# A change to a kernel

A Trainium2 kernel in raw Bass. Each change is traced through the code before it is run; then its result is given, and at the end why.

## The inputs

From the reference program:

~~~python
kernel_name = 'mk_adaln_attn_ffn_d1_seqx_r8_0cfcb1'
~~~

The reference program's inputs, by name, type and shape:

~~~text
x: float32 [8, 128, 128]
cond_1024: float32 [8, 128]
L0_cond_Wx: float32 [128, 128]
L0_cond_Wh: float32 [128, 128]
L0_cond_b: float32 [128]
L0_attn_latent_w: float32 [128, 36]
L0_attn_latent_b: float32 [36]
L0_attn_Wd_w: float32 [16, 128, 36]
L0_attn_Wd_b: float32 [16, 36]
L0_attn_out_w: float32 [576, 128]
L0_attn_out_b: float32 [128]
L0_cond2_conv_b: float32 [128]
L0_cond2_Wp: float32 [128, 128]
L0_cond2_bp: float32 [128]
L0_cond2_Ws: float32 [128, 64]
L0_cond2_bs: float32 [64]
L0_cond2_A_log: float32 [64]
L0_cond2_dt_log: float32 [64]
L0_cond2_Wo: float32 [64, 128]
L0_cond2_bo: float32 [128]
L0_ffn_Wqkv: float32 [6, 128, 3072]
L0_ffn_q_scale: float32 [6, 64]
L0_ffn_k_scale: float32 [6, 64]
L0_ffn_Wo: float32 [6, 1024, 128]
L0_ffn_ln_g: float32 [6, 128]
L0_ffn_ln_b: float32 [6, 128]
L0_ffn_W1: float32 [6, 128, 682]
L0_ffn_b1: float32 [6, 682]
L0_ffn_W2: float32 [6, 341, 128]
L0_ffn_b2: float32 [6, 128]
~~~

## The kernel

This version passes the check below. Parts that the changes do not touch are left out, as marked.

~~~python
from contextlib import ExitStack
import concourse.bass as bass
import numpy as np
from concourse import mybir
ALU = mybir.AluOpType
ACT = mybir.ActivationFunctionType
AX_X = mybir.AxisListType.X
F32 = mybir.dt.float32
BF16 = mybir.dt.bfloat16
F32R = mybir.dt.float32r
I32 = mybir.dt.int32
P = 128
NB = 8
T = 128
D = 128
MASKED = -1e30
AH, AL = 16, 36
ODD = 64
SN = 64
DEPTH, FH, FD, WIN = 6, 16, 64, 32
INNER = FH * FD
FI = 341
FI_CUTS = [(0, 128), (128, 256), (256, FI)]
HALF = FD // 2
UNITS = DEPTH * NB
PV_CUTS = [(0, 6), (6, 11), (11, 16)]
BANK = 512
TANH_CLAMP = 7.99881172180175781
SMALL_SQ = float(np.float32(0.0004) * np.float32(0.0004))
TANH_N = (-2.76076847742355e-16, 2.00018790482477e-13, -8.60467152213735e-11, 5.12229709037114e-08,
          1.48572235717979e-05, 6.37261928875436e-04, 4.89352455891786e-03)
TANH_Q = (1.19825839466702e-06, 1.18534705686654e-04, 2.26843463243900e-03, 4.89352518554385e-03)
BLOCKS = (TANH_N[0:4], TANH_N[3:7], TANH_Q)
CLEAR = ((0, 0, 0), (0, 2, 5), (0, 3, 8))
UPPER = -4096
REST_BANKS_H, REST_BANKS_X = (2, 3), (4, 6)
SUM_BANKS_X = REST_BANKS_H
OWN_BANKS = (5, 7)
Q_TERMS = 7
OFFSET = 12.0
UNROLL = 4
RING = 4
def constants():
    half = np.arange(0, FD, 2, dtype=np.float32)
# ... lines 45 to 49 left out
    scale = (base[None, :] ** power[:, None]).astype(np.float32)
# ... lines 51 to 58 left out
    return {
# ... lines 60 to 63 left out
        "masks": np.stack([np.tile(causal, (1, 4)), np.tile(window, (1, 4))], 1).astype(np.float32),
    }
def parts_of(c, mask):
    c = np.float32(c)
    upper = (c.view(np.int32) & np.int32(mask)).view(np.float32)
    return float(upper), float(c - upper)
def heads_of(tile, n, d=FD):
    return tile.rearrange("p (h d) -> p h d", d=d)
def program(nc, A, out):
    ctx = ExitStack()
    with ctx:
        def sb(name, shape, dt=F32):
            return ctx.enter_context(nc.sbuf_tensor(name, shape, dt))
        def sem(name):
            return ctx.enter_context(nc.semaphore(name))
        bank = ctx.enter_context(nc.psum_tensor("bank", [P, 8, BANK], F32))
        eye = sb("eye", [P, P])
# ... lines 81 to 88 left out
        wh = sb("wh", [D, D])
# ... lines 90 to 120 left out
        X = sb("X", [P, NB, D])
        with nc.sbuf_tensor("diag_h", [P, 2, NB, D], F32R) as diag_h, nc.sbuf_tensor(
# ... lines 123 to 169 left out
        part = sb("part", [P, 2, NB])
        own_at = [0, 0]
        def own(which, *shape):
            size, at = int(np.prod(shape)), own_at[which]
            own_at[which] = at + size
            flat = bank[:, OWN_BANKS[which], at:at + size]
            if len(shape) == 1:
                return flat
            names = "abc"[:len(shape)]
            return flat.rearrange("p (%s) -> p %s" % (" ".join(names), " ".join(names)),
                                  **dict(zip(names[1:], shape[1:])))
        pre = own(0, NB)
        offset = sb("offset", [P, 2])
        offset16 = sb("offset16", [1, D + BANK], BF16)
        signs = sb("signs", [P, 2])
# ... lines 185 to 206 left out
        diag = [tile[:] for tile in diag_tiles]
        tri = [tile[:] for tile in (qT, kT)]
# ... lines 209 to 212 left out
        adds = [qkv_w[:, n, :].rearrange("p (n i c) -> p n i c", n=NB, c=3) for n in range(2)]
        bias_at = [tile[:, :, D - 1, 2] for tile in adds]
        chain = [qkv_w[:, n, :].rearrange("p (n i) -> p n i", n=NB) for n in range(2)]
        ring = nc.dram_tensor('diag_ring', (RING, P, 2, NB, D), F32, kind='Internal').ap()
# ... lines 217 to 235 left out
        split_h = sem("split_h")
        x_split = sem("x_split")
        guess_placed = sem("guess_placed_h")
        minus_placed = [sem("minus_placed_h%d" % half) for half in range(2)]
        diag_upper_h = sem("diag_upper_h")
        diag_lower_h = [sem("diag_lower_h%d" % half) for half in range(2)]
# ... lines 242 to 248 left out
        x_scanned = sem("x_scanned")
# ... lines 250 to 253 left out
        sum_ready = [sem("sum_h"), sem("sum_x")]
# ... lines 255 to 258 left out
        diff_ready = sem("diff_h")
        rest_ready = [sem("rest_h"), sem("rest_x")]
        rest_placed = [sem("rest_placed_h"), sem("rest_placed_x")]
# ... lines 262 to 335 left out
        LAYER_LOADS = 7 * 16
        IN_CONST, IN_ATT, IN_GATE = 8 * 16, 11 * 16, 8 * 16
        block = ctx.enter_context(nc.Block())
        def slots(eng, units, stages, slot):
            def run(i):
                slot(i, i % 2, *(0 <= i - n < units for n in range(stages)), i < units - 1)
            for i in range(4):
                run(i)
            with eng.Fori(2, units // 2 - 1) as pair:
                slot(2 * pair, 0, *[True] * stages, True)
                slot(2 * pair + 1, 1, *[True] * stages, True)
            for i in range(units - 2, units + stages - 1):
                run(i)
        def value(eng, x):
            return x if isinstance(x, int) else eng.snap(x)
        def place(eng, unit):
            return value(eng, unit % NB), value(eng, unit // NB), value(eng, (unit // NB) % 2)
        def one(tile, n):
            return tile[:, n] if isinstance(n, int) else tile[:, bass.ds(n, 1)].rearrange(
                "p a n -> p (a n)")
        def column(name):
            return A[name].rearrange("(p a) -> p a", a=1)
        def over_rows(ap, n):
            return ap.rearrange("(a n) -> a n", a=1).to_broadcast([P, n])
# ... lines 360 to 398 left out
                def row(name):
                    return A[name][bass.ds(layer, 1)]
# ... lines 401 to 410 left out
            def send_diagonals_x(step, slot):
                for d in range(2):
                    src = x_part[d][:, step, :] if isinstance(step, int) else x_part[d][:, bass.ds(step, 1), :].rearrange(
                        "p a n -> p (a n)")
                    dst = bass.AP(ring.tensor, (slot * P * 2 + d) * NB * D, [[2 * NB * D + 1, P], [D, NB], [1, 1]])
                    sp.dma_start(dst, src.unsqueeze(2), allow_slow_non_contiguous=True).then_inc(diag_x_sent, 16)
            def bring_diagonals_x(slot, half):
                rows = slice(4 * half, 4 * half + 4)
                sp.dma_start(diag[1][:, :, rows, :].bitcast(F32), ring[slot][:, :, rows, :]).then_inc(diag_x_ready[half], 16)
            def clear_ring(slot):
                for d in range(2):
                    sp.dma_start(ring[slot][:, d], o_fin[:]).then_inc(ring_clear, 16)
# ... lines 423 to 462 left out
        def _(pool):
# ... lines 464 to 470 left out
            pool.memset(signs[:, 0:1], 1.0)
            pool.memset(signs[:, 1:2], -1.0).then_inc(rnn_const, 1)
            pool.wait_ge(rnn_const, 1)
            for block_, series in enumerate(BLOCKS):
                if block_ != 1:
                    pool.memset(f_add[:, :, block_, 0:1], series[0])
                for r in range(3):
# ... lines 478 to 481 left out
                    pool.memset(rest_seq[:, 3 * block_ + r::9, 3:4], c_low)
            pool.memset(guess_x[:, :, 0:1], OFFSET).then_inc(rnn_const, 1)
            pool.memset(wd[:], 0.0)
            pool.memset(latw[:], 0.0)
# ... lines 486 to 507 left out
            def triangle(n, src, half, done):
                rows = slice(4 * half, 4 * half + 4)
                pool.tensor_tensor(tri[n][:, rows, :], upto[:].unsqueeze(1).to_broadcast([P, 4, D]),
                                   src[:, rows].unsqueeze(2).to_broadcast([P, 4, D]), ALU.mult).then_inc(done, 1)
            def place_sums_x(half, count):
                rows = slice(4 * half, 4 * half + 4)
                src = guess_x[:, rows, 1:]
                pool.wait_ge(guessed, count)
                pool.tensor_tensor(adds[1][:, rows, :, 1], src,
                                   offset[:, 0:1].unsqueeze(2).to_broadcast([P, 4, D]), ALU.add)
                pool.tensor_scalar(adds[1][:, rows, 0:D - 1, 2], src[:, :, 0:D - 1], -1.0, OFFSET, ALU.mult, ALU.add).then_inc(
                    sum_placed[1], 1)
            def diagonal(n, d, half, values, done):
                rows = slice(4 * half, 4 * half + 4)
                pool.tensor_tensor(diag[n][:, d, rows, :], eye[:].unsqueeze(1).to_broadcast([P, 4, D]),
                                   values.unsqueeze(2).to_broadcast([P, 4, D]), ALU.mult).then_inc(done, 1)
            def minus_h(count):
                pool.wait_ge(guess_placed, count)
                pool.tensor_tensor(adds[0][:, 0:4, 0:D - 1, 2], adds[0][:, 0:4, 0:D - 1, 1],
                                   signs[:, 1:2].unsqueeze(2).to_broadcast([P, 4, D - 1]), ALU.mult).then_inc(minus_placed[0], 1)
            def at_step(m):
                return xT[:, bass.ds(m, 1), :].rearrange("p a n -> p (a n)")
            pool.wait_ge(in_x, 64)
            pool.tensor_scalar(minus_eye, eye[:], -1.0, None, ALU.mult).then_inc(rnn_const, 1)
            pool.wait_ge(xT_sb, 2)
            for half in range(2):
# ... lines 534 to 538 left out
            with pool.Fori(0, T) as t:
                this, two = value(pool, t + 1), value(pool, 2 * t)
                counts = [value(pool, two + n) for n in (1, 2, 3, 4)]
                pool.wait_ge(h_static, this)
                triangle(0, h_now[:], 1, tri_h_second)
                pool.wait_ge(split_h, this)
                diagonal(0, 0, 0, part[:, 0, 0:4], diag_upper_h)
                diagonal(0, 1, 0, part[:, 1, 0:4], diag_lower_h[0])
                diagonal(0, 0, 1, part[:, 0, 4:8], diag_upper_h)
                pool.tensor_copy(hT[:, bass.ds(t, 1), :].rearrange("p a n -> p (a n)"), h_now[:]).then_inc(h_ready, 1)
                minus_h(counts[0])
                later = at_step(value(pool, t + 2))
                for half in range(2):
                    pool.wait_ge(sum_ready[1], counts[2 + half])
                    triangle(1, later, half, tri_x)
                pool.wait_ge(x_scanned, this)
                place_sums_x(0, counts[2])
                place_sums_x(1, counts[3])
# ... lines 557 to 560 left out
            pool.tensor_tensor(x_tok[:], x_tok[:], outb[:].unsqueeze(1).to_broadcast([P, NB, D]),
                               ALU.add).then_inc(pool_up, 1)
            def keep(i, par, new, mid, old, ahead):
                if mid:
                    pool.wait_ge(a_x1, value(pool, i))
                    pool.tensor_copy(one(X1, value(pool, i - 1)), x1s[:, 1 - par, :]).then_inc(a_kept, 1)
            slots(pool, NB, 3, keep)
            def slot(i, par, new, score, mid, old, ahead):
                def link(ins, semaphore, count):
                    ins.then_inc(semaphore, 1)
                    pool.wait_ge(semaphore, count)
                i = value(pool, i)
                def chunk(c):
# ... lines 574 to 576 left out
                    o, c_, s_ = (r.rearrange("p (h s d) -> p h s d", s=2, d=HALF)
                                 for r in (qk[:, c, :], rot_c[:, c % 2, :], rot_s[:, c % 2, :]))
                    pool.tensor_tensor(o, c_, s_[:, :, ::-1, :], ALU.add).then_inc(rot_sum, 1)
                    heads_summed = value(pool, four + (c + 1))
                    pool.wait_ge(pool_up, 1)
# ... lines 582 to 589 left out
                def norm():
                    half = place(pool, i - 2)[2]
                    pool.wait_ge(var_ready, i - 1)
                    link(pool.tensor_tensor(rstd[:, 0:1], mv[:, 1:2], eps[:], ALU.add), ln_link, i - 1)
                    pool.tensor_tensor(rstd[:, 1:2], rstd[:, 0:1], halfs[:, 0:1], ALU.pow).then_inc(rstd_ready, 1)
                    pool.tensor_tensor(xmb[:, par, :], xm[:, par, :], one(b2, half), ALU.add).then_inc(xmb_ready, 1)
                if new:
                    twelve = value(pool, 12 * i)
# ... lines 598 to 603 left out
        @block.scalar
        def _(act):
            act.wait_ge(xT_pe, 2)
            act.copy(xT[:, 0:T, 4:8].rearrange("c t b -> c b t"), heads_of(bank[:, 1, :], 4, T)).then_inc(xT_sb, 1)
            act.wait_ge(bp_pe, 1)
            act.activation(bpc[:], bank[:, 3, 0:1], ACT.Identity, bias=bp[:], scale=1.0).then_inc(bpc_ready, 1)
            def lower_h():
                for n in range(4, 8):
                    ins = act.activation(diag[0][:, 1, n, :], eye[:], ACT.Copy, scale=part[:, 1, n:n + 1])
                ins.then_inc(diag_lower_h[1], 1)
            def triangle_mid():
                for n in (2, 3):
                    ins = act.activation(tri[0][:, n, :], upto[:], ACT.Copy, scale=h_now[:, n:n + 1])
                ins.then_inc(tri_h_mid, 1)
            def take_sums_x(half, count):
                sums_ = bank[:, SUM_BANKS_X[half], :]
                act.wait_ge(sum_ready[1], count)
                act.activation(guess_x[:, 4 * half:4 * half + 4, 1:], sums_.rearrange("p (n k) -> p n k", k=D),
                               ACT.Identity, bias=offset[:, 1:2], scale=1.0).then_inc(guessed, 1)
                act.activation(bank[:, REST_BANKS_X[half], :], sums_, ACT.Identity, bias=offset[:, 0:1],
                               scale=-1.0).then_inc(less_guess, 1)
            def place_guess_h(half, count):
                act.wait_ge(sum_ready[0], count)
                act.activation(adds[0][:, 4 * half:4 * half + 4, :, 1], bank[:, half, :].rearrange("p (n k) -> p n k", k=D),
                               ACT.Identity, bias=offset[:, 0:1], scale=1.0).then_inc(guess_placed, 1)
            def less_guess_of_h():
                act.activation(bank[:, REST_BANKS_H[1], :], bank[:, 1, :], ACT.Identity, bias=offset[:, 1:2],
                               scale=-1.0).then_inc(less_guess_h, 1)
            def place_minus_h():
                act.activation(adds[0][:, 4:8, 0:D - 1, 2],
                               bank[:, 1, :].rearrange("p (n k) -> p n k", k=D)[:, :, 0:D - 1], ACT.Identity,
                               bias=offset[:, 1:2], scale=-1.0).then_inc(minus_placed[1], 1)
            def place_rests_x(half, count):
                act.wait_ge(rest_ready[1], count)
                act.copy(adds[1][:, 4 * half:4 * half + 4, :, 0],
                         bank[:, REST_BANKS_X[half], :].rearrange("p (n i) -> p n i", i=D)).then_inc(rest_placed[1], 1)
            def place_rests_h(half, count):
                act.wait_ge(rest_ready[0], count)
                for m in range(2):
                    rows = slice(4 * half + 2 * m, 4 * half + 2 * m + 2)
                    act.copy(adds[0][:, rows, :, 0],
                             bank[:, REST_BANKS_H[half], 2 * m * D:2 * m * D + 2 * D].rearrange(
                                 "p (n i) -> p n i", i=D)).then_inc(rest_placed[0], 1)
            act.wait_ge(in_x, 64)
            act.wait_ge(rnn_const, 2)
# ... lines 649 to 654 left out
            with act.Fori(0, T) as t:
                this, two = value(act, t + 1), value(act, 2 * t)
                counts = [value(act, two + n) for n in (1, 2, 3, 4)]
                act.wait_ge(h_static, this)
                triangle_mid()
                act.wait_ge(less_guess, counts[1])
                place_guess_h(0, counts[0])
                place_guess_h(1, counts[1])
                less_guess_of_h()
                act.wait_ge(split_h, this)
                lower_h()
                place_rests_h(0, counts[0])
                place_minus_h()
                place_rests_h(1, counts[1])
                act.wait_ge(sum_placed[1], counts[1])
                act.wait_ge(rest_placed[1], counts[1])
                take_sums_x(0, counts[2])
                take_sums_x(1, counts[3])
                act.wait_ge(x_scanned, this)
                place_rests_x(0, counts[2])
                place_rests_x(1, counts[3])
            def latent(i, par, new, mid, old, ahead):
# ... lines 677 to 679 left out
                def exp(n, sub):
                    act.wait_ge(a_sub, sub)
                    act.activation(prob[:, 1024 * n:1024 * n + 1024], prob[:, 1024 * n:1024 * n + 1024], ACT.Exp,
                                   scale=float(D // AH) ** -0.5).then_inc(a_exp, 1)
                def probs(c):
                    act.wait_ge(a_pT, four + (c - 3))
                    act.copy(probT[:, 4 * c:4 * c + 4, :], heads_of(bank[:, 4 + c % 2, :], 4, T)).then_inc(a_pTe, 1)
                if new:
                    act.wait_ge(a_kv, i + 1)
                    act.activation(kvT[:, par, :], bank[0:ODD + AL, 7, 0:T], ACT.Identity, bias=latb[:],
                                   scale=1.0).then_inc(a_kvT, 1)
                if mid:
                    exp(1, two)
# ... lines 693 to 706 left out
                if old:
# ... lines 708 to 711 left out
                    act.activation(one(gate_c, b), bank[SN:2 * SN, 0, 0:T], ACT.Tanh, bias=bpc[SN:2 * SN, :],
                                   scale=1.0).then_inc(g_pre, 1)
                if mid:
                    act.wait_ge(a_zT, two - 1)
# ... lines 716 to 724 left out
            act.wait_ge(g_a, 1)
            act.activation(gate_e[:], gate_e[:], ACT.Exp, scale=-1.0).then_inc(g_a, 1)
            act.wait_ge(g_a, 2)
            act.activation(gate_e[:], gate_e[:], ACT.Ln, bias=1.0).then_inc(g_a, 1)
            def bring(unit, par):
                act.wait_ge(x_ready, unit + 1)
                act.copy(xs[:, par, :], one(X, place(act, unit)[0])).then_inc(xs_ready, 1)
            def shifted(unit, par):
                act.wait_ge(xT_ready, unit + 1)
                act.copy(xsT[0:64, par, :], bank[0:64, 4, 0:T])
                act.copy(xsT[64:128, par, 1:T], bank[64:128, 4, 0:T - 1]).then_inc(xsT_ready, 1)
# ... lines 736 to 739 left out
                def square(c):
                    act.wait_ge(qkv_ready, value(act, 6 * i) + (c + 1))
                    if c >= 2 or score:
                        act.wait_ge(ss_ready, four + (c - 1))
                    act.activation(sq[:, c % 2, :], bank[:, c % 2, :], ACT.Square).then_inc(sq_ready, 1)
                def values(c):
                    act.wait_ge(qkv_ready, value(act, 6 * i) + (c + 5))
                    if mid:
                        act.wait_ge(pv_ready, 3 * i - 3)
                    act.copy(v_aug[:, par, 8 * c:8 * c + 8, 0:FD], heads_of(bank[:, c, :], 8)).then_inc(v_ready, 1)
                def exp(n, sub):
                    act.wait_ge(s_sub, sub)
                    act.activation(prob[:, 1024 * n:1024 * n + 1024], prob[:, 1024 * n:1024 * n + 1024], ACT.Exp,
                                   scale=8.0).then_inc(s_exp, 1)
                def probs(c):
                    act.wait_ge(pT_ready, four + (c - 7))
                    act.copy(probT[:, 4 * c:4 * c + 4, :], heads_of(bank[:, 4 + c % 2, :], 4, T)).then_inc(pT_copied, 1)
                def turned(c):
                    act.wait_ge(qkT_ready, four + (c - 3))
                    dst = (qT, kT)[c % 2]
                    h = 4 * (c // 2)
                    act.copy(dst[:, h:h + 4, :], heads_of(bank[:, 4 + c % 2, :], 4, T)).then_inc(qkT_copied, 1)
# ... lines 762 to 813 left out
            shifted(0, 0)
            act.copy(warm[:], eye[:, 0:2]).then_inc(warm_ready, 1)
            act.wait_ge(warm_ready, 1)
            slots(act, UNITS, 4, slot)
        @block.vector
        def _(dve):
# ... lines 820 to 837 left out
            count = [0]
            def step(ins):
                count[0] += 1
                ins.then_inc(rnn_op, 1)
                return count[0]
            def after(n):
                dve.wait_ge(rnn_op, n)
            def upper(dst, src):
                return step(dve.tensor_scalar(dst.bitcast(I32), src.bitcast(I32), UPPER, None, ALU.bitwise_and))
            def tt(dst, a, b, op):
                return step(dve.tensor_tensor(dst, a, b, op))
            def open_step(this):
                dve.wait_ge(h_made, this)
                dve.tensor_copy(h_now[:], h_own).then_inc(h_static, 1)
                dve.tensor_tensor(tri[0][:, 0:2, :], upto[:].unsqueeze(1).to_broadcast([P, 2, D]),
                                  h_own[:, 0:2].unsqueeze(2).to_broadcast([P, 2, D]), ALU.mult).then_inc(tri_h_first, 1)
                n_u = upper(part[:, 0, :], h_own)
                after(n_u)
                dve.tensor_tensor(part[:, 1, :], h_own, part[:, 0, :], ALU.subtract).then_inc(split_h, 1)
            def difference_h(half, count):
                sums_ = bank[:, half, :].rearrange("p (n k) -> p n k", k=D)
                dst = bank[:, REST_BANKS_H[half], :].rearrange("p (n k) -> p n k", k=D)
                placed = adds[0][:, 4 * half:4 * half + 4, :, 1]
                dve.wait_ge(guess_placed, count)
                dve.tensor_scalar(dst[:, :, 0:1], sums_[:, :, 0:1], -1.0, OFFSET, ALU.mult, ALU.add)
                dve.scalar_tensor_tensor(out=dst[:, :, 1:], in0=sums_[:, :, 0:D - 1], scalar=-OFFSET, in1=placed[:, :, 1:],
                                         op0=ALU.add, op1=ALU.subtract).then_inc(diff_ready, 1)
            def fold(n, a, b):
                return dve.tensor_reduce((pre, bias_at[0])[n][:, a:b], chain[n][:, a:b, :], AX_X, ALU.add)
            def placed_x(halves):
                dve.wait_ge(rest_placed[1], halves)
                dve.wait_ge(sum_placed[1], halves)
            def products(dst, a, b):
                return tt(dst, a.unsqueeze(3).to_broadcast([P, a.shape[1], 2, 2]),
                          b.unsqueeze(2).to_broadcast([P, a.shape[1], 2, 2]), ALU.mult)
            def tanh():
# ... lines 874 to 936 left out
                dve.tensor_tensor_scan(
                    q_trace.rearrange("p n k -> p (n k)"), q_keep.rearrange("p n k -> p (n k)"),
                    q_seq[:].rearrange("p n k -> p (n k)"), 0.0, ALU.mult, ALU.add).then_inc(h_made, 1)
            dve.wait_ge(rnn_const, 2)
            dve.wait_ge(in_x, 64)
            dve.wait_ge(in_rnn, 48)
            for n, w in enumerate((wh, wx)):
                w_upper = w_tmp[:, n, :]
                after(upper(w_upper, w[:]))
                dve.tensor_copy(w_part[:, n, 0], w_upper)
                dve.tensor_tensor(w_part[:, n, 1], w[:], w_upper, ALU.subtract).then_inc(w_split, 1)
            dve.wait_ge(xT_sb, 2)
            after(upper(x_part[0], xT[:, 0:T, :]))
            dve.tensor_tensor(x_part[1], xT[:, 0:T, :], x_part[0], ALU.subtract).then_inc(x_split, 1)
            dve.tensor_copy(bias_at[1], rnn_b[:].to_broadcast([P, NB])).then_inc(x_split, 1)
            open_step(1)
            with dve.Fori(0, T // UNROLL) as turn:
                count[0] = 0
                dve.sem_clear(rnn_op)
                for u in range(UNROLL):
                    t = UNROLL * turn + u
                    this, two = value(dve, t + 1), value(dve, 2 * t)
                    counts = [value(dve, two + n) for n in (1, 2, 3, 4)]
                    quarters = [value(dve, 4 * t + n) for n in (1, 2, 3, 4)]
                    def placed_h(m):
                        dve.wait_ge(rest_placed[0], quarters[m])
                        if m % 2 == 0:
                            dve.wait_ge(minus_placed[m // 2], this)
                    placed_x(counts[0])
                    n_x = step(fold(1, 0, 4))
                    difference_h(0, counts[0])
                    placed_x(counts[1])
                    fold(1, 4, 8).then_inc(x_scanned, 1)
                    after(n_x)
                    for m in range(4):
                        placed_h(m)
                        if m == 2:
                            dve.wait_ge(x_scanned, this)
                        n_h = step(fold(0, 2 * m, 2 * m + 2))
                    after(n_h)
                    tanh()
                    open_step(value(dve, t + 2))
            def maxima(n, ready, done_max, done_sub, count):
                scores = bank[:, 2:4, :].rearrange("p a (h t) -> p (a h) t", t=T)
                dve.wait_ge(ready, count + 1)
                dve.tensor_reduce(mx[:, n, :], scores, AX_X, ALU.max).then_inc(done_max, 1)
                dve.wait_ge(done_max, count + 1)
                dve.tensor_tensor(prob[:, 1024 * n:1024 * n + 1024].rearrange("p (h t) -> p h t", t=T), scores,
                                  mx[:, n, :].unsqueeze(2).to_broadcast([P, 8, T]), ALU.subtract).then_inc(done_sub, 1)
            def latent(i, par, new, mid, old, ahead):
                i = value(dve, i)
                if new:
                    for c in (0, 1):
                        dve.wait_ge(a_q, 2 * i + (c + 1))
                        dve.tensor_tensor(qT[0:ODD + AL, 4 * c:4 * c + 4, :], heads_of(bank[0:ODD + AL, c, :], 4, T),
                                          wdb[:, 4 * c:4 * c + 4].unsqueeze(2).to_broadcast([ODD + AL, 4, T]),
                                          ALU.add).then_inc(a_qT, 1)
                    maxima(0, a_s, a_mx, a_sub, 2 * i)
                if mid:
# ... lines 996 to 1006 left out
                if mid:
                    j = value(dve, i - 1)
                    dve.wait_ge(a_o, i)
                    if not (isinstance(i, int) and i < 3):
                        dve.wait_ge(a_kept, i - 2)
                    dve.tensor_tensor(x1s[:, 1 - par, :], bank[:, 6, 0:D], one(x_tok, j), ALU.add).then_inc(a_x1, 1)
            dve.wait_ge(in_att, IN_ATT)
            dve.wait_ge(pool_up, 3)
            slots(dve, NB, 3, latent)
            last = [0]
            def link(ins):
                last[0] += 1
                ins.then_inc(g_v, 1)
                dve.wait_ge(g_v, last[0])
# ... lines 1021 to 1039 left out
            def slot(i, par, new, score, mid, old, ahead):
# ... lines 1041 to 1045 left out
                def rotate(c):
                    head = heads_of(bank[:, c % 2, :], 8)
                    dve.wait_ge(sq_ready, four + (c + 1))
                    if c >= 2 or score:
                        dve.wait_ge(rot_sum, twelve + (3 * c - 5))
                    for n, dst in ((0, rot_c), (1, rot_s)):
                        table = rope_l[:, bass.ds(layer, 1), 2 * (c % 2) + n, :]
                        ins = dve.tensor_tensor(heads_of(dst[:, c % 2, :], 8), head, table.to_broadcast([P, 8, FD]),
                                                ALU.mult)
                    ins.then_inc(rot_ready, 1)
                    dve.tensor_reduce(ss[:, c, :], heads_of(sq[:, c % 2, :], 8), AX_X, ALU.add).then_inc(ss_ready, 1)
                def normalise(c):
                    a, b = PV_CUTS[c]
                    o = bank[:, 6 + c % 2, 0:(b - a) * (FD + 1)].rearrange("p (h d) -> p h d", d=FD + 1)
                    rd = rden[:, a:b]
                    three = 3 * i + (c - 5)
                    dve.wait_ge(pv_ready, three)
                    dve.reciprocal(rd, o[:, :, FD]).then_inc(pv_den, 1)
                    dve.wait_ge(pv_den, three)
                    dve.tensor_tensor(heads_of(att[:, a * FD:b * FD], b - a), o[:, :, 0:FD],
                                      rd.unsqueeze(2).to_broadcast([P, b - a, FD]), ALU.mult).then_inc(att_ready, 1)
# ... lines 1067 to 1081 left out
                if old:
# ... lines 1083 to 1085 left out
                    dve.wait_ge(hg_ready, count)
                    dve.tensor_tensor(gate_in[:], bank[:, 7, 0:FI], bias[:, FI:2 * FI], ALU.add).then_inc(gate_ready, 1)
                    dve.wait_ge(hg_ready, count + 1)
                    dve.tensor_tensor(bank[:, 6, 0:FI], bank[:, 6, 0:FI], bias[:, 0:FI], ALU.add).then_inc(val_ready, 1)
                if old:
                    dve.wait_ge(val_ready, i - 2)
                    dve.wait_ge(gelu_ready, i - 2)
                    dve.tensor_tensor(hg[:], bank[:, 6, 0:FI], gate_g[:], ALU.mult).then_inc(mul_ready, 1)
                if mid:
                    mine = xm[:, par, :]
                    dve.wait_ge(o_ready, i - 1)
                    dve.tensor_tensor(mine, bank[:, 6, 0:D], one(X, place(dve, i - 2)[0]), ALU.add).then_inc(xm_ready, 1)
                    dve.wait_ge(sh_ready, i - 1)
                    dve.bn_stats(stats[:, 0, :], mine[:, 0:64])
# ... lines 1100 to 1104 left out
                if old:
                    dve.wait_ge(y_ready, i - 2)
                    dve.wait_ge(xmb_ready, i - 2)
                    dve.tensor_tensor(one(X, batch_k), bank[:, 7, 0:D], xmb[:, 1 - par, :], ALU.add).then_inc(x_ready, 1)
                if mid:
                    dve.wait_ge(rstd_ready, i - 1)
# ... lines 1111 to 1115 left out
            dve.wait_ge(x_ready, NB + UNITS)
            dve.tensor_tensor(o_fin[:], X[:], X1[:], ALU.add).then_inc(fin_ready, 1)
        @block.tensor
        def _(pe):
            pe.wait_ge(in_x, 64)
            for half in range(2):
                for b in range(4):
                    ins = pe.transpose(bank[:, half, b * T:(b + 1) * T], x_tok[:, 4 * half + b, :], eye[:])
                ins.then_inc(xT_pe, 1)
            pe.transpose(bank[:, 2, 0:NB], cond[:], eye[0:NB, 0:NB]).then_inc(cond_pe, 1)
            pe.wait_ge(in_const, IN_CONST)
            pe.matmul(bank[:, 3, 0:1], wp[:], conv_b[:], start=True, stop=True).then_inc(bp_pe, 1)
            def times(dst, n, w, d, a, b):
                return pe.matmul(dst, w_part[:, n, w], diag[n][:, d, a:b, :].rearrange("p n k -> p (n k)"),
                                 start=False, stop=True, skip_group_check=True)
            def sums_x(half, count):
                pe.wait_ge(tri_x, count)
                pe.matmul(bank[:, SUM_BANKS_X[half], :], wx[:], tri[1][:, 4 * half:4 * half + 4, :].rearrange("p n k -> p (n k)"),
                          start=True, stop=True).then_inc(sum_ready[1], 1)
            def offset_h():
                for half in range(2):
                    pe.matmul(bank[:, half, :], offset16[:, 0:D], offset16[:, D:], start=True, stop=True,
                              skip_group_check=True)
            def sums_h(half, a, b):
                return pe.matmul(bank[:, half, (a - 4 * half) * D:(b - 4 * half) * D], wh[:],
                                 tri[0][:, a:b, :].rearrange("p n k -> p (n k)"), start=False, stop=True,
                                 skip_group_check=True)
            def rests_x(half, count, landed):
                a, b = 4 * half, 4 * half + 4
                at = bank[:, REST_BANKS_X[half], :]
                rows = at.rearrange("p (n k) -> p n k", k=D)
                pe.wait_ge(guessed, count)
                pe.wait_ge(less_guess, count)
                pe.matmul(rows, eye[:], guess_x[:, a:b, 0:D], start=False, stop=True, skip_group_check=True)
                pe.wait_ge(diag_x_ready[half], landed)
                for d in range(2):
                    for w in range(2):
                        ins = times(at, 1, w, d, a, b)
                ins.then_inc(rest_ready[1], 1)
# ... lines 1155 to 1160 left out
                ins = pe.matmul(bank[:, bnk, :], eye[:], x_tok[:, 0:4, :].rearrange("p n k -> p (n k)"), start=True, stop=True)
            ins.then_inc(banks_begun, 1)
            sums_x(0, 1)
            sums_x(1, 2)
            rests_x(0, 1, 16)
            rests_x(1, 2, 16)
            offset_h()
            with pe.Fori(0, T) as t:
                this, two = value(pe, t + 1), value(pe, 2 * t)
                counts = [value(pe, two + n) for n in (1, 2, 3, 4)]
                landed = value(pe, 16 * t + 32)
                quarters = [value(pe, 4 * t + n) for n in (2, 4)]
                pe.wait_ge(tri_h_first, this)
                sums_h(0, 0, 2)
                pe.wait_ge(tri_h_mid, this)
                sums_h(0, 2, 4).then_inc(sum_ready[0], 1)
                pe.wait_ge(tri_h_second, this)
                sums_h(1, 4, 8).then_inc(sum_ready[0], 1)
                for half in range(2):
                    if half == 0:
                        pe.wait_ge(diff_ready, this)
                    else:
                        pe.wait_ge(guess_placed, counts[1])
                        pe.wait_ge(less_guess_h, this)
                        pe.matmul(bank[:, REST_BANKS_H[1], :].rearrange("p (n k) -> p n k", k=D)[:, :, 1:], eye[:],
                                  adds[0][:, 4:8, 0:D - 1, 1], start=False, stop=True, skip_group_check=True)
                    for d, made, count in ((0, diag_upper_h, counts[half]), (1, diag_lower_h[half], this)):
                        pe.wait_ge(made, count)
                        for w in range(2):
                            ins = times(bank[:, REST_BANKS_H[half], :], 0, w, d, 4 * half, 4 * half + 4)
                    ins.then_inc(rest_ready[0], 1)
                for half in range(2):
                    pe.wait_ge(rest_placed[0], quarters[half])
                    sums_x(half, counts[2 + half])
                for half in range(2):
                    rests_x(half, counts[2 + half], landed)
                pe.wait_ge(minus_placed[1], this)
                offset_h()
            def transposed(dst, src, cols, n, done):
                for m in range(n):
                    ins = pe.transpose(dst[:, m * T:(m + 1) * T], src[:, cols + m * P:cols + (m + 1) * P], eye[:])
                ins.then_inc(done, 1)
            def prob_block(h):
                return 1024 * (h // 8) + 512 * (h % 2) + P * (h % 8 // 2)
            def probs_transposed(c, done):
                for m in range(4):
                    at = prob_block(4 * c + m)
                    ins = pe.transpose(bank[:, 4 + c % 2, m * T:(m + 1) * T], prob[:, at:at + P], eye[:])
                ins.then_inc(done, 1)
            def mask(which):
                for bnk in (2, 3):
                    pe.matmul(bank[:, bnk, :], eye16[:], masks[:, which, :], start=True, stop=True)
            def scores(n, q, k, width, done):
                for m in range(4):
                    for odd in (0, 1):
                        rows = slice(64 * odd, 64 * odd + width)
                        ins = pe.matmul(bank[:, 2 + odd, m * T:(m + 1) * T], q[rows, 4 * n + m, :], k(rows, 4 * n + m),
                                        start=False, stop=True, skip_group_check=True)
                ins.then_inc(done, 1)
            def latent(i, par, new, mid, old, ahead):
# ... lines 1221 to 1224 left out
                def probs(c):
                    pe.wait_ge(a_exp, two + (c // 2 - 1))
                    if c >= 2:
                        pe.wait_ge(a_pTe, four + (c - 5))
                    elif old:
                        pe.wait_ge(a_zTe, two + (c - 3))
                    probs_transposed(c, a_pT)
                def all_scores(n):
                    if n == 1 or mid:
                        pe.wait_ge(a_sub, two + n)
                    mask(0)
                    pe.wait_ge(a_qT, two + (n + 1))
                    scores(n, qT, lambda rows, m: kvT[rows, par, :], AL, a_s)
                if new:
                    hb = hT[:, 1:, bass.ds(i, 1)].rearrange("c t a -> c (t a)")
                    if mid and not old:
                        pe.wait_ge(a_kna, i)
                    pe.matmul(bank[0:ODD + AL, 7, 0:T], latw[:], hb, start=True, stop=True).then_inc(a_kv, 1)
                    for c in (0, 1):
                        if mid:
# ... lines 1245 to 1251 left out
                    pe.wait_ge(a_kvT, i + 1)
                    pe.transpose(bank[:, 7, T:T + ODD + AL], kvT[:, par, :], eye[0:ODD + AL, 0:ODD + AL]).then_inc(
                        a_kn, 1)
                if mid:
# ... lines 1256 to 1315 left out
            def turn(unit, par):
                pe.wait_ge(xs_ready, unit + 1)
                pe.transpose(bank[:, 4, 0:T], xs[:, par, :], eye[:]).then_inc(xT_ready, 1)
# ... lines 1319 to 1328 left out
                def project(c):
                    at = (0, INNER, BANK, INNER + BANK, 2 * INNER, 2 * INNER + BANK)[c]
                    if c >= 2:
                        pe.wait_ge(rot_ready, four + (c - 1))
                    elif score:
                        pe.wait_ge(v_ready, two + (c - 1))
                    pe.matmul(bank[:, c % 2, :], xsT[:, par, :], w[:, at:at + BANK], start=True,
                              stop=True).then_inc(qkv_ready, 1)
                def probs(c):
                    if c % 2 == 0:
                        pe.wait_ge(s_exp, two + (c // 2 - 3))
                    if score:
                        pe.wait_ge(qkT_copied, four + (c - 3))
                    elif c < 2:
                        pe.wait_ge(attT_copied, two + (c - 5))
                    else:
                        pe.wait_ge(pT_copied, four + (c - 9))
                    probs_transposed(c, pT_ready)
                def turn_qk(c):
                    pe.wait_ge(qk_ready, four + (c - 3))
                    if c < 2 and old:
                        pe.wait_ge(attT_copied, two + (c - 5))
                    elif c >= 2 and mid:
                        pe.wait_ge(pT_copied, four + (c - 9))
                    elif c >= 2 or mid:
                        pe.wait_ge(qkT_copied, four + (c - 5))
                    transposed(bank[:, 4 + c % 2, :], qk[:, c, :], 0, 4, qkT_ready)
                def masked(n):
                    if n == 1 or mid:
                        pe.wait_ge(s_sub, two + (n - 2))
                    mask(1)
                def all_scores(n):
                    pe.wait_ge(qkT_copied, four + (2 * n - 2))
                    scores(n, qT, lambda rows, m: kT[rows, m, :], FD, s_ready)
# ... lines 1363 to 1377 left out
                def widen():
                    pe.wait_ge(xnT_copied, i - 2)
                    for c in (0, 1):
                        if mid:
                            pe.wait_ge(att_ready, 3 * i + (c - 4))
                        elif c == 0:
                            pe.wait_ge(x_ready, i + 5)
                        pe.matmul(bank[:, 7 - c, 0:FI], xnT[:], w1_k[:, (1 - c) * FI:(2 - c) * FI],
                                  start=True, stop=True).then_inc(hg_ready, 1)
                def turn_att(c):
                    pe.wait_ge(att_ready, 3 * i - 3)
                    pe.wait_ge(pT_copied, four + (c - 5))
                    transposed(bank[:, 4 + c, :], att, 512 * c, 4, attT_ready)
                def attention_out():
                    wo_j = o_w[:, bass.ds(place(pe, i - 2)[2], 1)]
                    pe.wait_ge(attT_copied, two - 2)
                    if old:
                        pe.wait_ge(mul_ready, i - 2)
                    for m in range(8):
                        ins = pe.matmul(bank[:, 6, 0:D], attT[:, m, :], wo_j[:, :, m, :].rearrange("p a n -> p (a n)"),
                                        start=(m == 0), stop=(m == 7))
                    ins.then_inc(o_ready, 1)
                def turn_hidden():
                    pe.wait_ge(mul_ready, i - 2)
                    for m, (a, b) in enumerate(FI_CUTS):
                        ins = pe.transpose(bank[0:b - a, 7, m * T:(m + 1) * T], hg[:, a:b], eye[:])
                    ins.then_inc(hgT_ready, 1)
                def narrow():
                    pe.wait_ge(hgT_copied, i - 2)
                    for m, (a, b) in enumerate(FI_CUTS):
                        ins = pe.matmul(bank[:, 7, 0:D], hgT[0:b - a, m, :],
                                        w2_k[0:b - a, :, m, :].rearrange("p a n -> p (a n)"),
                                        start=(m == 0), stop=(m == 2))
                    ins.then_inc(y_ready, 1)
# ... lines 1412 to 1473 left out
_INS = ["x", "cond_1024", "L0_cond_Wx", "L0_cond_Wh", "L0_cond_b", "L0_attn_latent_w", "L0_attn_latent_b",
# ... lines 1475 to 1478 left out
_OUT = ((NB, T, D), "float32")
def kernel(**inputs):
# ... lines 1481 to 1486 left out
    for name, a in given.items():
        arrays[f"in_{name}"] = a
        aps[name] = nc.dram_tensor(f"in_{name}", a.shape, mybir.dt.from_np(a.dtype), kind="ExternalInput").ap()
    out = nc.dram_tensor("out_0", _OUT[0], F32, kind="ExternalOutput").ap()
# ... lines 1491 to 1493 left out
~~~

## The check

Each version is built for the chip and then run in the instruction-level simulator with its race detector on. The run must end, and the outputs must be finite and agree with the reference within bounds. A version can fail by a data race, a semaphore race, a deadlock, NaN or inf, wrong values, a read of memory that it has not written, or a refusal by the build. The simulator fills memory that was never written with NaN and refuses most reads of bytes that still belong to an earlier tile.

## Change 1, to the kernel above

~~~diff
--- before.py
+++ after.py
@@ -35,6 +35,7 @@
 UPPER = -4096
 REST_BANKS_H, REST_BANKS_X = (2, 3), (4, 6)
 SUM_BANKS_X = REST_BANKS_H
+SUMS_H = ((0, 2, 4), (2, 4, 0), (4, 8, 1))
 OWN_BANKS = (5, 7)
 Q_TERMS = 7
 OFFSET = 12.0
@@ -521,10 +522,6 @@
                 rows = slice(4 * half, 4 * half + 4)
                 pool.tensor_tensor(diag[n][:, d, rows, :], eye[:].unsqueeze(1).to_broadcast([P, 4, D]),
                                    values.unsqueeze(2).to_broadcast([P, 4, D]), ALU.mult).then_inc(done, 1)
-            def minus_h(count):
-                pool.wait_ge(guess_placed, count)
-                pool.tensor_tensor(adds[0][:, 0:4, 0:D - 1, 2], adds[0][:, 0:4, 0:D - 1, 1],
-                                   signs[:, 1:2].unsqueeze(2).to_broadcast([P, 4, D - 1]), ALU.mult).then_inc(minus_placed[0], 1)
             def at_step(m):
                 return xT[:, bass.ds(m, 1), :].rearrange("p a n -> p (a n)")
             pool.wait_ge(in_x, 64)
@@ -546,7 +543,7 @@
                 diagonal(0, 1, 0, part[:, 1, 0:4], diag_lower_h[0])
                 diagonal(0, 0, 1, part[:, 0, 4:8], diag_upper_h)
                 pool.tensor_copy(hT[:, bass.ds(t, 1), :].rearrange("p a n -> p (a n)"), h_now[:]).then_inc(h_ready, 1)
-                minus_h(counts[0])
+                diagonal(0, 1, 1, part[:, 1, 4:8], diag_lower_h[1])
                 later = at_step(value(pool, t + 2))
                 for half in range(2):
                     pool.wait_ge(sum_ready[1], counts[2 + half])
@@ -607,10 +604,6 @@
             act.copy(xT[:, 0:T, 4:8].rearrange("c t b -> c b t"), heads_of(bank[:, 1, :], 4, T)).then_inc(xT_sb, 1)
             act.wait_ge(bp_pe, 1)
             act.activation(bpc[:], bank[:, 3, 0:1], ACT.Identity, bias=bp[:], scale=1.0).then_inc(bpc_ready, 1)
-            def lower_h():
-                for n in range(4, 8):
-                    ins = act.activation(diag[0][:, 1, n, :], eye[:], ACT.Copy, scale=part[:, 1, n:n + 1])
-                ins.then_inc(diag_lower_h[1], 1)
             def triangle_mid():
                 for n in (2, 3):
                     ins = act.activation(tri[0][:, n, :], upto[:], ACT.Copy, scale=h_now[:, n:n + 1])
@@ -622,17 +615,19 @@
                                ACT.Identity, bias=offset[:, 1:2], scale=1.0).then_inc(guessed, 1)
                 act.activation(bank[:, REST_BANKS_X[half], :], sums_, ACT.Identity, bias=offset[:, 0:1],
                                scale=-1.0).then_inc(less_guess, 1)
-            def place_guess_h(half, count):
+            def place_guess_h(third, count):
+                a, b, at = SUMS_H[third]
                 act.wait_ge(sum_ready[0], count)
-                act.activation(adds[0][:, 4 * half:4 * half + 4, :, 1], bank[:, half, :].rearrange("p (n k) -> p n k", k=D),
+                act.activation(adds[0][:, a:b, :, 1], bank[:, at, 0:(b - a) * D].rearrange("p (n k) -> p n k", k=D),
                                ACT.Identity, bias=offset[:, 0:1], scale=1.0).then_inc(guess_placed, 1)
             def less_guess_of_h():
                 act.activation(bank[:, REST_BANKS_H[1], :], bank[:, 1, :], ACT.Identity, bias=offset[:, 1:2],
                                scale=-1.0).then_inc(less_guess_h, 1)
-            def place_minus_h():
-                act.activation(adds[0][:, 4:8, 0:D - 1, 2],
-                               bank[:, 1, :].rearrange("p (n k) -> p n k", k=D)[:, :, 0:D - 1], ACT.Identity,
-                               bias=offset[:, 1:2], scale=-1.0).then_inc(minus_placed[1], 1)
+            def place_minus_h(half, count):
+                rows = slice(4 * half, 4 * half + 4)
+                act.wait_ge(guess_placed, count)
+                act.activation(adds[0][:, rows, 0:D - 1, 2], adds[0][:, rows, 0:D - 1, 1], ACT.Copy,
+                               scale=-1.0).then_inc(minus_placed[half], 1)
             def place_rests_x(half, count):
                 act.wait_ge(rest_ready[1], count)
                 act.copy(adds[1][:, 4 * half:4 * half + 4, :, 0],
@@ -658,13 +653,13 @@
                 act.wait_ge(h_static, this)
                 triangle_mid()
                 act.wait_ge(less_guess, counts[1])
-                place_guess_h(0, counts[0])
-                place_guess_h(1, counts[1])
+                thirds = [value(act, 3 * t + n) for n in (1, 2, 3)]
+                for third in range(3):
+                    place_guess_h(third, thirds[third])
                 less_guess_of_h()
-                act.wait_ge(split_h, this)
-                lower_h()
+                place_minus_h(0, thirds[1])
                 place_rests_h(0, counts[0])
-                place_minus_h()
+                place_minus_h(1, thirds[2])
                 place_rests_h(1, counts[1])
                 act.wait_ge(sum_placed[1], counts[1])
                 act.wait_ge(rest_placed[1], counts[1])
@@ -854,14 +849,14 @@
                 n_u = upper(part[:, 0, :], h_own)
                 after(n_u)
                 dve.tensor_tensor(part[:, 1, :], h_own, part[:, 0, :], ALU.subtract).then_inc(split_h, 1)
-            def difference_h(half, count):
-                sums_ = bank[:, half, :].rearrange("p (n k) -> p n k", k=D)
-                dst = bank[:, REST_BANKS_H[half], :].rearrange("p (n k) -> p n k", k=D)
-                placed = adds[0][:, 4 * half:4 * half + 4, :, 1]
-                dve.wait_ge(guess_placed, count)
+            def difference_h(third, placed, count):
+                a, b, at = SUMS_H[third]
+                sums_ = bank[:, at, 0:(b - a) * D].rearrange("p (n k) -> p n k", k=D)
+                dst = bank[:, REST_BANKS_H[0], a * D:b * D].rearrange("p (n k) -> p n k", k=D)
+                dve.wait_ge(guess_placed, placed)
                 dve.tensor_scalar(dst[:, :, 0:1], sums_[:, :, 0:1], -1.0, OFFSET, ALU.mult, ALU.add)
-                dve.scalar_tensor_tensor(out=dst[:, :, 1:], in0=sums_[:, :, 0:D - 1], scalar=-OFFSET, in1=placed[:, :, 1:],
-                                         op0=ALU.add, op1=ALU.subtract).then_inc(diff_ready, 1)
+                dve.scalar_tensor_tensor(out=dst[:, :, 1:], in0=sums_[:, :, 0:D - 1], scalar=-OFFSET,
+                                         in1=adds[0][:, a:b, 1:, 1], op0=ALU.add, op1=ALU.subtract).then_inc(diff_ready, 1)
             def fold(n, a, b):
                 return dve.tensor_reduce((pre, bias_at[0])[n][:, a:b], chain[n][:, a:b, :], AX_X, ALU.add)
             def placed_x(halves):
@@ -957,20 +952,22 @@
                     t = UNROLL * turn + u
                     this, two = value(dve, t + 1), value(dve, 2 * t)
                     counts = [value(dve, two + n) for n in (1, 2, 3, 4)]
+                    thirds = [value(dve, 3 * t + n) for n in (1, 2)]
                     quarters = [value(dve, 4 * t + n) for n in (1, 2, 3, 4)]
                     def placed_h(m):
                         dve.wait_ge(rest_placed[0], quarters[m])
                         if m % 2 == 0:
                             dve.wait_ge(minus_placed[m // 2], this)
                     placed_x(counts[0])
-                    n_x = step(fold(1, 0, 4))
-                    difference_h(0, counts[0])
+                    n_x = step(fold(1, 0, 2))
+                    for third in range(2):
+                        difference_h(third, thirds[third], counts[third])
                     placed_x(counts[1])
-                    fold(1, 4, 8).then_inc(x_scanned, 1)
+                    fold(1, 2, 8).then_inc(x_scanned, 1)
                     after(n_x)
                     for m in range(4):
                         placed_h(m)
-                        if m == 2:
+                        if m == 1:
                             dve.wait_ge(x_scanned, this)
                         n_h = step(fold(0, 2 * m, 2 * m + 2))
                     after(n_h)
@@ -1133,13 +1130,13 @@
                 pe.matmul(bank[:, SUM_BANKS_X[half], :], wx[:], tri[1][:, 4 * half:4 * half + 4, :].rearrange("p n k -> p (n k)"),
                           start=True, stop=True).then_inc(sum_ready[1], 1)
             def offset_h():
-                for half in range(2):
-                    pe.matmul(bank[:, half, :], offset16[:, 0:D], offset16[:, D:], start=True, stop=True,
+                for at in (4, 0, 1):
+                    pe.matmul(bank[:, at, :], offset16[:, 0:D], offset16[:, D:], start=True, stop=True,
                               skip_group_check=True)
-            def sums_h(half, a, b):
-                return pe.matmul(bank[:, half, (a - 4 * half) * D:(b - 4 * half) * D], wh[:],
-                                 tri[0][:, a:b, :].rearrange("p n k -> p (n k)"), start=False, stop=True,
-                                 skip_group_check=True)
+            def sums_h(third):
+                a, b, at = SUMS_H[third]
+                pe.matmul(bank[:, at, 0:(b - a) * D], wh[:], tri[0][:, a:b, :].rearrange("p n k -> p (n k)"), start=False,
+                          stop=True, skip_group_check=True).then_inc(sum_ready[0], 1)
             def rests_x(half, count, landed):
                 a, b = 4 * half, 4 * half + 4
                 at = bank[:, REST_BANKS_X[half], :]
@@ -1164,6 +1161,7 @@
             sums_x(1, 2)
             rests_x(0, 1, 16)
             rests_x(1, 2, 16)
+            pe.wait_ge(rest_placed[1], 1)
             offset_h()
             with pe.Fori(0, T) as t:
                 this, two = value(pe, t + 1), value(pe, 2 * t)
@@ -1171,16 +1169,16 @@
                 landed = value(pe, 16 * t + 32)
                 quarters = [value(pe, 4 * t + n) for n in (2, 4)]
                 pe.wait_ge(tri_h_first, this)
-                sums_h(0, 0, 2)
+                sums_h(0)
                 pe.wait_ge(tri_h_mid, this)
-                sums_h(0, 2, 4).then_inc(sum_ready[0], 1)
+                sums_h(1)
                 pe.wait_ge(tri_h_second, this)
-                sums_h(1, 4, 8).then_inc(sum_ready[0], 1)
+                sums_h(2)
                 for half in range(2):
                     if half == 0:
-                        pe.wait_ge(diff_ready, this)
+                        pe.wait_ge(diff_ready, counts[1])
                     else:
-                        pe.wait_ge(guess_placed, counts[1])
+                        pe.wait_ge(guess_placed, value(pe, 3 * t + 3))
                         pe.wait_ge(less_guess_h, this)
                         pe.matmul(bank[:, REST_BANKS_H[1], :].rearrange("p (n k) -> p n k", k=D)[:, :, 1:], eye[:],
                                   adds[0][:, 4:8, 0:D - 1, 1], start=False, stop=True, skip_group_check=True)
@@ -1194,7 +1192,7 @@
                     sums_x(half, counts[2 + half])
                 for half in range(2):
                     rests_x(half, counts[2 + half], landed)
-                pe.wait_ge(minus_placed[1], this)
+                pe.wait_ge(rest_placed[1], counts[2])
                 offset_h()
             def transposed(dst, src, cols, n, done):
                 for m in range(n):
~~~

### Trace

1. The diff, hunk by hunk.
- Constants: `SUMS_H = ((0, 2, 4), (2, 4, 0), (4, 8, 1))`, read as rows a..b and PSUM bank.
- Pool: `minus_h` goes. `diagonal(0, 1, 1, part[:, 1, 4:8], diag_lower_h[1])` comes in.
- Activation: `lower_h` and its `split_h` wait go. `place_guess_h` runs in thirds, and `place_minus_h(half, count)` negates SBUF for both halves.
- Vector: `difference_h` runs for thirds 0 and 1. The x folds become 0:2 and 2:8, and the `x_scanned` wait moves to m == 1.
- Tensor: `offset_h` covers banks 4, 0, 1 and `sums_h` increments three times. The `diff_ready` and `guess_placed` counts change. `rest_placed[1]` replaces `minus_placed[1]` before `offset_h`.

2. Counts. `sum_ready[0]` rises by 3 per step, and Activation waits 3t+1, 3t+2, 3t+3: 1, 2, 3 at t=0; 193, 194, 195 at t=64; 382, 383, 384 at t=127. `guess_placed` rises by 3: Vector waits 3t+1 and 3t+2, Tensor 3t+3, and `place_minus_h` 3t+2 and 3t+3. `diff_ready` rises by 2, and Tensor waits `counts[1]` = 2t+2. `minus_placed[0]`, `minus_placed[1]` and `diag_lower_h[1]` each rise by 1, matching `this`. Each has one incrementing engine in the printed loop, so the counts agree.

3. Shapes. Thirds 0 and 1 use 2·128 = 256 columns of banks 4 and 0. Third 2 uses all 512 columns of bank 1. Vector writes bank 2 columns 0:256 and then 256:512. Every matmul stays inside one bank. The new `scalar_tensor_tensor` has one PSUM input and one SBUF input, which the Trainium skill's PSUM page allows.

4. Bank 4 is also `REST_BANKS_X[0]`. Can `offset_h` overwrite x rests that are still being read? At t, `place_rests_x(0, counts[2])` reads bank 4 and raises `rest_placed[1]` to 2t+3, and Tensor waits `pe.wait_ge(rest_placed[1], counts[2])`. That is 3 at t=0, 131 at t=64 and 257 at t=127. Before the loop Tensor waits for 1. Activation lines 649 to 654 are left out, but the retained in-loop wait for `counts[1]` = 2 at t=0 comes before any in-loop increment, so they must supply both prologue increments. Closed for the loop by the new wait.

5. Can Activation overwrite bank 4 in `take_sums_x(0)` while Vector still reads h sums there? Vector third 0 reads bank 4 and increments `diff_ready`. Tensor waits for 2t+2 before the half-0 `times`, then raises `rest_ready[0]`. `place_rests_h(0, counts[0])` waits for that, earlier in Activation's queue than `take_sums_x(0)`. The overwrite is ordered.

6. Are the accumulate bits of bank 4 right? `offset_h` uses `start=True` over 512 columns and 128 partitions, so every bit ends set. `sums_h(0)` with `start=False` adds to the offset. Later Activation seeds bank 4 with negated sums and `rests_x` adds with `start=False`. Activation writes leave the bits alone, as the skill's PSUM page says, so the addition holds. Bank 2 keeps bits from `sums_x`, with `start=True` over its whole width.

7. Bank conflicts inside a step. Tensor may write bank 0 while Activation reads bank 4. Vector reads bank 4 only after `guess_placed` 3t+1, when Activation has moved to bank 0. Vector reads bank 0 only after 3t+2, when Activation is on bank 1. Activation writes bank 3 in `less_guess_of_h` while Vector writes bank 2. Vector's bank-2 writes follow Activation's earlier x reads through `guess_placed`. No two engines meet in one bank.

8. The removed `minus_placed[1]` wait guarded Activation's bank-1 read for the minus values. The new minus reads `adds[0]` in SBUF. The remaining bank-1 readers are `place_guess_h(2)` and `less_guess_of_h`, and Tensor waits `less_guess_h` for `this`. Bank 0's readers finish before `diff_ready` 2t+2. Both banks are free when `offset_h` comes.

9. Values of the minus. The old form was -sums + `offset[:, 1:2]`; the guess is sums + `offset[:, 0:1]`. Vector computes sums - OFFSET minus the placed neighbour and seeds column 0 with -sums + OFFSET, which fits `offset` = (-12, +12). The old minus was therefore 12 - sums, exactly the negated guess, since negation commutes with rounding. `ACT.Copy` with scale -1 gives the same number. Its fill lines are left out, but every printed use agrees.

10. Read after write in the minus. `place_minus_h(0, thirds[1])` waits `guess_placed` 3t+2, covering rows 0..3. The second waits 3t+3, covering rows 4..7. These waits order the same-engine reads through SBUF. Component 2 at D-1 is excluded by `0:D - 1`, so the bias written by the x fold survives.

11. The folds. `fold(1, 0, 2)` writes bias rows 0..1 and `after(n_x)` covers m=0. Rows 2..3 are now written by `fold(1, 2, 8)`, which increments `x_scanned`; m=1 reads them after `dve.wait_ge(x_scanned, this)`. The moved wait fits the moved row boundary. Reading x rows 2..7 follows `placed_x(counts[1])`.

12. The Pool `minus_h` increment also told Vector that earlier Pool work was done. Does Pool's copy of `h_now` into `hT` now race with the next `open_step`? The new `diagonal` follows the copy on Pool and increments `diag_lower_h[1]`. Each Q7 core works through its own partitions in order. Tensor waits for that increment before `rest_ready[0]` reaches 2t+2. Activation then places half 1, and Vector waits `quarters[3]` before `open_step`. That chain closes `h_now`, and also Pool's read of `part[:, 1, 4:8]`.

13. The new diagonal's write. Pool has already waited `split_h` for `this`, so `part` is ready. The previous Tensor read of `diag[0][:, 1, 4:8]` finished before the folds that led to `h_static`. All operands are SBUF, legal for Pool. The dropped Activation wait on `split_h` guarded only `lower_h`'s reads.

14. Writes of `adds[0]` at t+1 start after `h_static` t+2, which follows all folds of t. Tensor's read of `adds[0][:, 4:8, 0:D - 1, 1]` ended before `rest_ready[0]` 2t+2, so nothing reads those bytes late.

15. Can the new Tensor wait deadlock? `rest_placed[1]` 2t+3 needs `rest_ready[1]` 2t+3, issued by Tensor just before, and `x_scanned` t+1. Vector's x fold needs only `guess_placed` 3t+2 and prior x placements. None needs the pending `offset_h`. At t=127 the same producers run. After the loop, banks 0, 1 and 4 have no remaining h reader.

16. Forecast: no fault follows from the printed lines. The riskiest access is `offset_h` clearing bank 4, closed by `pe.wait_ge(rest_placed[1], counts[2])`. Next is the `h_now` reuse, closed through `diag_lower_h[1]`. Residual doubt lies in left-out lines and in the extra snapped values, on which the Trainium skill does not say. The version is expected to pass.

Verdict before the run: it passes the check (chance of passing: 87 in 100).

### Result

The version passed the check.

## Why change 1 passed

A near version failed with a data race:

~~~text
PsumBankConflict: PSUM bank conflict (core 0): PE WRITE(bank) and the earlier Activation READ(bank) both use PSUM bank 4, partitions 0-31, and nothing orders them: the earlier instruction is Activation instruction #25 and engine PE is only synchronized with Activation instructions through #24.
Prior Instruction I-1015 : ACT TensorCopy wait:S[rest_x]>=R[Activation_tmp_1003] out=[dt.float32@qkv_w_set+3072:[[6144, 128], [3, 512]]] in=[dt.float32@bank_set+2048:[[4096, 128], [1, 512]]]  update:S[rest_placed_x]++1
[cut]
~~~

From that version to this one:

~~~diff
--- before.py
+++ after.py
@@ -1193,5 +1193,5 @@
                 for half in range(2):
                     rests_x(half, counts[2 + half], landed)
-                pe.wait_ge(minus_placed[1], this)
+                pe.wait_ge(rest_placed[1], counts[2])
                 offset_h()
             def transposed(dst, src, cols, n, done):
~~~

`offset_h` now writes bank 4 as well as banks 0 and 1, but bank 4 is also `REST_BANKS_X[0]`. In the same trip `rests_x(0, ...)` accumulates there, and `place_rests_x(0, counts[2])` reads the result at the end of Activation's work. The line that keeps this right is `pe.wait_ge(rest_placed[1], counts[2])`. At trip t it requires 2t+3 increments: two from the prologue, two per earlier trip, and the one from this trip's half-0 copy.

The near version had `pe.wait_ge(minus_placed[1], this)` there. Activation raises that semaphore in `place_minus_h(1, thirds[2])`, before `take_sums_x` and `place_rests_x`, so it says nothing about the bank-4 copy. The message names the pair: a PE write and an Activation read of bank 4, where the read waits on `rest_x`, reads `bank_set+2048` (4 × 512 elements, bank 4) and updates `rest_placed_x`. PE was synchronized through Activation #24, and the read is #25.

The deciding rule is in the message, and the Trainium skill's PSUM page agrees: two engines on one bank and quadrant must be ordered. The dropped wait is not missed, because `less_guess_h` at `this` covers the last Activation read of bank 1.

The trace in hindsight. The forecast was right. Step 4 decided it: it asked whether `offset_h` overwrites x rests still being read, and closed that with the wait whose absence the near version's message reports. Its values recount: 2t+3 gives 3, 131 and 257 at t = 0, 64 and 127. Step 8 correctly showed why the removed `minus_placed[1]` wait was no longer needed. Step 4's prologue increments and step 9's fill of `offset` rest on left-out lines, inferred from printed waits and uses. The pass settles both doubts for the simulator, together with the deadlock question of step 15 and the `h_now` reuse of step 12. How the version behaves on a chip is not run.

To carry over. When a change adds a PSUM bank to a matmul that rewrites banks for the next trip, list every other use of that bank in the trip, and check that the wait before the matmul covers the last reader itself, not only an earlier instruction of the same engine.
